# A change to a kernel

A Trainium2 kernel in raw Bass for eight cores. Each change is traced through the code before it is run; then its result is given, and at the end why.

## The inputs

From the reference program:

~~~python
kernel_name = 'mk_seq_preln_d1_jaxref_1024_773b11'
def setup_inputs(seed: int = 0):
    np.random.seed(seed)
    _w = jnp.asarray
    def _L0_attn_setup():
        import jax, jax.numpy as jnp
        import numpy as np
        key = jax.random.key(seed)
        ks = jax.random.split(key, 5)
        B, T, D = (4, 4096, 1024)
        x = jax.random.normal(ks[0], (B, T, D), dtype=jnp.float32)
        Wqkv = jax.random.normal(ks[1], (D, 3 * D), dtype=jnp.float32) * D ** (-0.5)
        bqkv = jax.random.normal(ks[2], (3 * D,), dtype=jnp.float32) * 0.02
        Wout = jax.random.normal(ks[3], (D, D), dtype=jnp.float32) * D ** (-0.5)
        bout = jax.random.normal(ks[4], (D,), dtype=jnp.float32) * 0.02
        return {'x': x, 'Wqkv': Wqkv, 'bqkv': bqkv, 'Wout': Wout, 'bout': bout}
    _L0_attn_in = _L0_attn_setup()
    def _L0_ffn_setup():
        import jax, jax.numpy as jnp
        import numpy as np
        LN_EPS = 1e-05
        def layer_norm(x, g, b):
            mu = jnp.mean(x, axis=-1, keepdims=True)
            var = jnp.mean(jnp.square(x - mu), axis=-1, keepdims=True)
            return (x - mu) * jax.lax.rsqrt(var + LN_EPS) * g + b
        def ternary_quant(w):
            scale = 1.0 / jnp.clip(jnp.mean(jnp.abs(w)), 1e-05)
            wq = jnp.clip(jnp.round(w * scale), -1.0, 1.0) / scale
            return w + jax.lax.stop_gradient(wq - w)
        key = jax.random.key(seed)
        ks = jax.random.split(key, 3)
        dim, hidden = (1024, 4096)
        B, S = (8, 1024)
        x = jax.random.normal(ks[0], (B, S, dim), dtype=jnp.float32)
        w1 = jax.random.normal(ks[1], (hidden, dim), dtype=jnp.float32) * 0.02
        w2 = jax.random.normal(ks[2], (dim, hidden), dtype=jnp.float32) * 0.02
        return {'x': x, 'ln1_g': jnp.ones((dim,), jnp.float32), 'ln1_b': jnp.zeros((dim,), jnp.float32), 'w1': w1, 'b1': jnp.zeros((hidden,), jnp.float32), 'ln2_g': jnp.ones((hidden,), jnp.float32), 'ln2_b': jnp.zeros((hidden,), jnp.float32), 'w2': w2, 'b2': jnp.zeros((dim,), jnp.float32)}
    _L0_ffn_in = _L0_ffn_setup()
    _d = {
        "L0_attn_x": _L0_attn_in["x"],
        "L0_attn_Wqkv": _L0_attn_in["Wqkv"],
        "L0_attn_bqkv": _L0_attn_in["bqkv"],
        "L0_attn_Wout": _L0_attn_in["Wout"],
        "L0_attn_bout": _L0_attn_in["bout"],
        "L0_ffn_ln1_g": _L0_ffn_in["ln1_g"],
        "L0_ffn_ln1_b": _L0_ffn_in["ln1_b"],
        "L0_ffn_w1": _L0_ffn_in["w1"],
        "L0_ffn_b1": _L0_ffn_in["b1"],
        "L0_ffn_ln2_g": _L0_ffn_in["ln2_g"],
        "L0_ffn_ln2_b": _L0_ffn_in["ln2_b"],
        "L0_ffn_w2": _L0_ffn_in["w2"],
        "L0_ffn_b2": _L0_ffn_in["b2"],
    }
    _x0 = _d["L0_attn_x"]
    _d["L0_attn_x"] = jax.random.normal(jax.random.fold_in(jax.random.key(seed), 1), (8, 4096, 1024), dtype=_x0.dtype)
    del _x0
    return _d
~~~

## The kernel

This version passes the check below. Parts that the changes do not touch are left out, as marked.

~~~python
import numpy as np
import ml_dtypes
from contextlib import ExitStack
from itertools import islice
import concourse.bass as bass
import concourse.mybir as mybir
from concourse.bass_utils import run_bass_kernel_spmd
F32 = mybir.dt.float32
BF16 = mybir.dt.bfloat16
FP8 = mybir.dt.float8e4
I8 = mybir.dt.int8
AF = mybir.ActivationFunctionType
ALU = mybir.AluOpType
AX = mybir.AxisListType
D = 1024
# ... lines 16 to 18 left out
C_BQ = 0
# ... lines 20 to 33 left out
    def inc(self, inst, k=1):
        inst.then_inc(self.h, k)
        self.n += k
        return inst
def build_program(T):
    NT = T // 128
    NG = NT // 4
    nc = bass.Bass("TRN2", target_bir_lowering=False)
    x_d = nc.dram_tensor("x", [T, D], F32, kind="ExternalInput").ap()
# ... lines 43 to 59 left out
    def sb(name, shape, dtype):
        return es.enter_context(nc.sbuf_tensor(name, shape, dtype))
    with nc.sbuf_tensor("z1T", [128, 8 * T], BF16) as z1T:
        pass
    with nc.sbuf_tensor("hold_z", [128, 4 * T], F32) as hold_z:
        pass
    s1t = sb("s1t", [128, 16 * 256], BF16)
    s2t = sb("s2t", [128, 16 * 256], BF16)
    sb("pad_z23", [128, 2 * 8 * 512], BF16)
# ... lines 69 to 74 stand in the diff
    cols = sb("cols_sb", [128, N_COLS], F32)
    gb4 = sb("gb4", [128, 160], BF16)
    cst = sb("cst", [128, 4], F32)
# ... lines 78 to 81 left out
    kst = sb("kst", [128, 12], F32)
# ... lines 83 to 85 left out
    def sbA(name, shape, dtype):
        return esA.enter_context(nc.sbuf_tensor(name, shape, dtype))
# ... lines 88 to 91 left out
    with nc.sbuf_tensor("kb4", [128, 4 * D], F32) as kb4:
        pass
    wq = sbA("wq", [128, 8 * D], BF16)
    with nc.sbuf_tensor("hold_o", [128, 3 * D], F32) as hold_o:
# ... lines 96 to 99 left out
    with nc.sbuf_tensor("brow", [1, 2 * D], F32) as brow:
# ... lines 101 to 119 left out
    r82 = sbB("r82", [128, 2 * 512], I8)
# ... lines 121 to 132 left out
    rowsb = sbC("rowsb", [128, D], F32)
# ... lines 134 to 139 left out
    with nc.sbuf_tensor("hsum", [128, 256], F32) as hsum:
# ... lines 141 to 144 left out
    tps = p1.enter_context(nc.psum_tensor("tps", [128, D], BF16))
    mis = p1.enter_context(nc.psum_tensor("mis", [128, 512], F32))
    kvps = [p1.enter_context(nc.psum_tensor(f"kvps{i}", [128, D], F32)) for i in range(3)]
    p1.close()
    p2 = ExitStack()
    q0ps = p2.enter_context(nc.psum_tensor("q0ps", [128, 512], F32))
    p2.enter_context(nc.psum_tensor("pad_mis2", [128, 512], F32))
    q1ps = p2.enter_context(nc.psum_tensor("q1ps", [128, 512], F32))
    with nc.psum_tensor("zt2", [128, 1024], BF16) as zt2:
        pass
    q2ps = p2.enter_context(nc.psum_tensor("q2ps", [128, 512], F32))
    patt = [p2.enter_context(nc.psum_tensor(f"patt{i}", [128, D], F32)) for i in range(2)]
    p2.close()
    qps = [q0ps, q1ps, q2ps]
    p3 = ExitStack()
    with nc.psum_tensor("zt3", [128, 1024], BF16) as zt3:
# ... lines 161 to 166 stand in the diff
    p3.close()
    y1p = [y1p0, y1p1]
    def S(name):
        return Sem(nc, es, name)
# ... lines 171 to 176 stand in the diff
    kwl = [S(f"kwl{i}") for i in range(8)]
    vwl = [S(f"vwl{i}") for i in range(8)]
    wql = S("wql"); wol = [S(f"wol{i}") for i in range(2)]
    idl = S("idl"); coll = S("coll"); bkl = S("bkl"); bkm = S("bkm"); bkd = S("bkd"); boutl = S("boutl")
    b2l = S("b2l"); sell = S("sell")
    cini = S("cini"); gbd = S("gbd")
    bnd = S("bnd"); lsd = S("lsd"); h1d = S("h1d"); tpd = S("tpd"); hev = S("hev")
    kvm = S("kvm"); kve = S("kve"); knd = S("knd"); pd = S("pd"); acd = S("acd")
    wca = S("wca"); mrd = S("mrd"); mmm = S("mmm"); msc = S("msc"); q1d = S("q1d")
    kvf = S("kvf"); q0e = S("q0e"); wsd = S("wsd")
    qmm = S("qmm"); qrd = S("qrd"); nad = S("nad"); qnm = S("qnm"); qns = S("qns")
    atm = S("atm"); xbd = S("xbd"); x2d = S("x2d"); rsd = S("rsd"); r2d = S("r2d"); qev = S("qev"); qtd = S("qtd")
    q2d = S("q2d")
    y1d = S("y1d"); gld = S("gld"); sqd = S("sqd"); aqd = S("aqd"); h4d = S("h4d"); asd = S("asd")
    smm = S("smm"); vr2 = S("vr2"); sd2 = S("sd2"); y2d = S("y2d"); od = S("od")
    xnl = [S(f"xnl{i}") for i in range(2)]
    gsd = S("gsd"); grd = S("grd"); znd = S("znd"); ztd = S("ztd"); zad = S("zad")
    td = S("td"); ssd = S("ssd"); y2r = S("y2r")
    xb2 = S("xb2"); csm = S("csm"); rwd = S("rwd"); bcm = S("bcm"); cbd = S("cbd")
# ... lines 196 to 227 left out
    assert sorted(round_pos) == list(range(NQ1)) and sum(w[0] == "m2" for w in wseq) == 32
    assert wstep[round_seq[0]] >= STEP_M1 + 3 and STEP_M2 + 1 < NT
    def held_done(*buffers):
# ... lines 231 to 238 stand in the diff
    def w2_src(r):
        return w2t_d[r * 128:(r + 1) * 128, :]
    def w1_dst(i):
        c, qd = i // 4, i % 4
        return w1q[:, c * H + qd * 1024:c * H + (qd + 1) * 1024]
# ... lines 244 to 253 stand in the diff
            return w1_src(i)[:, hh * 512:(hh + 1) * 512]
        r, hh = (h - N1H) // 2, h % 2
        return w2_src(r)[:, hh * 512:(hh + 1) * 512]
    def half_dst(h):
        if h < N1H:
            i, hh = NQ1 + h // 2, h % 2
            return w1_dst(i)[:, hh * 512:(hh + 1) * 512]
# ... lines 261 to 266 stand in the diff
    def rows(dram, t):
        return dram[t * 128:(t + 1) * 128, :]
# ... lines 269 to 278 left out
    def qpsum(s, e):
        if s == 0 and 2 <= e < 6:
            return patt[(e - 2) // 2][:, (e % 2) * 512:(e % 2 + 1) * 512]
        return qps[e % 2 if s == 0 else (8 * s + e - 8) % 3][:, :]
# ... lines 283 to 298 left out
    def xnslot(n):
        o = ZIN * 2048 + (n % 2) * D
        return hold_z[:, o:o + D]
    def zrow(n):
        if n < 4:
# ... lines 304 to 310 stand in the diff
    def zmoving(slot, c):
        return z1T[:, slot * 4096 + c * 512:slot * 4096 + (c + 1) * 512]
# ... lines 313 to 316 left out
    def w2blk(r, hh):
        o = hh * 16384 + r * 512
# ... lines 319 to 361 left out
    with es, nc.Block() as block:
        @block.sync
        def _(sy):
            def load_x(n):
                xl[n % 4].inc(sy.dma_start(out=xslot(n), in_=rows(x_d, n % NT)), 16)
            def store_x2(t):
                sy.wait_ge(x2d.h, t + 1)
                x2s[t % 4].inc(sy.dma_start(out=rows(x2_d, t), in_=xslot(NT + t)), 16)
            def load_xn(n):
                if n < 2:
                    sy.wait_ge(qmm.h, 8 * (ZIN + 1))
                else:
                    sy.wait_ge(znd.h, n - 1)
                xnl[n % 2].inc(sy.dma_start(out=xnslot(n), in_=rows(x2_d, n)), 16)
# ... lines 376 to 378 left out
            sy.wait_ge(kwl[6].h, 16)
            load_x(3)
            for j in range(NT):
                sy.wait_ge(h1d.h, j + 1)
                if j < 4:
                    sy.wait_ge((vwl[1], vwl[3], vwl[5], vwl[7])[j].h, 16)
                load_x(j + 4)
                if j == 2:
                    sy.wait_ge(bkm.h, 2)
                    sy.wait_ge(vwl[6].h, 16)
                    for n in range(4):
# ... lines 390 to 404 stand in the diff
            load_xn(5)
# ... lines 406 to 412 stand in the diff
                g = k // 4
                if k % 4 == 0 and g + 1 < NG:
                    load_xn(4 * g + 6)
                    load_xn(4 * g + 7)
                sy.wait_ge(od.h, k + 1)
                ost[t % 4].inc(sy.dma_start(out=rows(out_d, t), in_=x2slot(t)), 16)
                if t + 4 < NT:
                    sy.wait_ge(ost[t % 4].h, 16 * (t // 4 + 1))
                    x2l[t % 4].inc(sy.dma_start(out=x2slot(t), in_=rows(x2_d, t + 4)), 16)
                if k % 4 == 3 and g + 2 < NG:
                    load_xn(4 * g + 8)
                    load_xn(4 * g + 9)
            for k in range(4):
                sy.wait_ge(ost[k].h, 16 * (NT // 4))
        @block.gpsimd
        def _(gp):
            for c in range(8):
                kwl[c].inc(gp.dma_start(out=wkv[:, c * 2 * D:c * 2 * D + D],
# ... lines 431 to 435 left out
            def accumulate(u):
                gp.wait_ge(pd.h, u + 1)
                gp.wait_ge(acd.h, u + 1)
                acd.inc(gp.tensor_tensor(out=acc[:, :], in0=acc[:, :], in1=vbuf(u),
                                         op=ALU.add))
            for j in range(NT):
                if j >= 1:
                    accumulate(j - 1)
                if 22 <= j < 26:
                    gp.wait_ge(wca.h, held_done(j - 22))
                    for c in (2 * (j - 22), 2 * (j - 22) + 1):
                        wql.inc(gp.dma_start(out=wq[:, c * D:(c + 1) * D],
                                             in_=wqkv_d[c * 128:(c + 1) * 128, 0:D]), 16)
                if j == 29:
                    gp.wait_ge(wca.h, held_done(4, 5, 6))
                    for c in range(6):
                        wol[0].inc(gp.dma_start(out=wout[:, c * D:(c + 1) * D],
                                                in_=wout_d[c * 128:(c + 1) * 128, :]), 16)
            accumulate(NT - 1)
            gp.wait_ge(acd.h, NT + 1)
            for c in range(6, 8):
                wol[1].inc(gp.dma_start(out=wout[:, c * D:(c + 1) * D],
                                        in_=wout_d[c * 128:(c + 1) * 128, :]), 16)
            def xb(t):
# ... lines 460 to 466 stand in the diff
                gp.wait_ge(qrd.h, 8 * s + e + 1)
                b = sq[:, (e % 2) * 512:(e % 2 + 1) * 512]
                if e == 0:
                    if s >= 1:
                        gp.wait_ge(qnm.h, s)
                    nad.inc(gp.tensor_copy(out=nacc[:, :], in_=b))
                else:
                    gp.wait_ge(nad.h, 7 * s + e)
                    nad.inc(gp.tensor_tensor(out=nacc[:, :], in0=nacc[:, :], in1=b,
# ... lines 476 to 478 left out
            xb(0)
            for e in range(4, 7):
# ... lines 481 to 492 stand in the diff
                    k = 32 * g + m
                    gp.wait_ge(sqd.h, k + 1)
                    a = accq[:, (g % 2) * 512:(g % 2 + 1) * 512]
                    b = sqb[:, (m % 2) * 512:(m % 2 + 1) * 512]
                    if m == 0:
                        if g >= 2:
                            gp.wait_ge(smm.h, g - 1)
                        aqd.inc(gp.tensor_copy(out=a, in_=b))
                    else:
                        gp.wait_ge(aqd.h, k)
                        aqd.inc(gp.tensor_tensor(out=a, in0=a, in1=b, op=ALU.add))
                if g == 0:
                    gp.wait_ge(cbd.h, 2)
                for t in range(4) if g == 0 else ():
                    gp.wait_ge(x2l[t % 4].h, 16 * (t // 4 + 1))
                    xb2.inc(gp.tensor_tensor(out=x2slot(t), in0=x2slot(t),
                                             in1=beta2b[:, :], op=ALU.add))
        @block.scalar
        def _(sc):
# ... lines 512 to 529 left out
            def consume(i):
# ... lines 531 to 544 left out
                else:
                    col = ch if kind == "m1" else 32 + ch
                    junk = wplace(i)
                    if i not in ring_of:
                        junk = jk[:, :]
                        sc.drain()
                    wca.inc(sc.activation(out=junk, in_=wplace(i), func=AF.Abs,
                                          accum_out=wpart[:, col:col + 1]))
                    if i not in ring_of:
                        sc.drain()
# ... lines 555 to 557 left out
            def h1_norm(n):
# ... lines 559 to 562 left out
                h1d.inc(sc.activation(out=h1[:, (n % 2) * D:(n % 2 + 1) * D], in_=xslot(n),
                                      func=AF.Identity, scale=st[:, 15:16],
                                      bias=st[:, 13:14]))
            def k_norm(j):
# ... lines 567 to 570 left out
                sc.drain()
# ... lines 572 to 584 left out
            for n in range(3, 6):
                ln_std(n, 1.0, cst[:, 0:1])
# ... lines 587 to 589 left out
            ln_std(6, 1.0, cst[:, 0:1])
# ... lines 591 to 593 left out
            for j in range(NK, NT):
                if NK < j < NT - 3:
                    ln_std(j + 3, 1.0, cst[:, 0:1])
                k_norm(j)
                if NK < j < NT - 3:
# ... lines 599 to 618 stand in the diff
                ps = qpsum(s, e)
                src = ps
                if s % 2 == 1:
                    src = ps.rearrange("p (r k) -> p r k", r=4)
                if s >= 1:
                    sc.wait_ge(atm.h, 4 * (s - 1) + e // 2 + 1)
                    qev.inc(sc.activation(out=qchunk(s, e), in_=src, func=AF.Identity,
                                          bias=cols[:, C_BQ + e:C_BQ + e + 1]))
# ... lines 627 to 630 left out
                elif s >= 1 and e == 0:
                    sc.wait_ge(nad.h, 7 * s)
                elif s >= 1:
                    sc.wait_ge(qnm.h, s)
                qrd.inc(sc.activation(out=sq[:, (e % 2) * 512:(e % 2 + 1) * 512],
                                      in_=ps, func=AF.Square,
                                      bias=cols[:, C_BQ + e:C_BQ + e + 1]))
            def z_std(s):
# ... lines 639 to 642 left out
                gsd.inc(sc.activation(out=wpart[:, 4 * s:4 * s + 4], in_=var, func=AF.Sqrt,
                                      scale=1.0 + EPS, bias=cst[:, 1:2]))
            def z_norm(n):
                g = n // 4
                sc.wait_ge(xnl[n % 2].h, 16 * (n // 2 + 1))
                sc.wait_ge(grd.h, g + 1)
                if n == 0:
                    sc.wait_ge(knd.h, NT)
                if n % 4 >= 2:
                    sc.wait_ge(ztd.h, n - 1)
                elif g >= 1:
                    sc.wait_ge(asd.h, 32 * g)
                    sc.wait_ge(h4d.h, 32 * g)
                    sc.wait_ge(sqd.h, 32 * g)
                znd.inc(sc.activation(out=zrow(n), in_=xnslot(n), func=AF.Identity,
                                      scale=wpart[:, n:n + 1],
                                      bias=wpart[:, 32 + n:33 + n]))
            def z_evac(n):
                sc.wait_ge(ztd.h, n + 1)
                src = zbank(n)
                for c in range(8):
                    last = sc.activation(out=zcol(n, c), in_=src[:, c * 128:(c + 1) * 128],
                                         func=AF.Identity,
                                         scale=cols[:, C_G1 + c:C_G1 + c + 1],
                                         bias=cols[:, C_B1L + c:C_B1L + c + 1])
                zad.inc(last)
# ... lines 669 to 675 left out
            for t in range(NT):
# ... lines 677 to 679 left out
                elif (t - 1) // 4 + 1 < NG:
                    q_chunk((t - 1) // 4 + 1, 2 * ((t - 1) % 4) + 1)
                if t == 0:
                    for h in range(3, 7):
# ... lines 684 to 689 stand in the diff
                                          in_=first32(qtr[:, :], 4), func=AF.Sqrt))
                    if s >= 1:
# ... lines 692 to 708 stand in the diff
                if k >= 2:
                    sc.wait_ge(aqd.h, k - 1)
# ... lines 711 to 713 left out
            def gelu(k):
# ... lines 715 to 717 left out
                    sc.wait_ge(asd.h, k - 3)
                gld.inc(sc.activation(out=h4r[:, (m % 4) * 512:(m % 4 + 1) * 512],
# ... lines 720 to 725 stand in the diff
                gelu(k)
            for g in range(NG):
                for m in range(32):
                    k = 32 * g + m
                    if k >= 2:
# ... lines 731 to 736 stand in the diff
                    z_norm(n)
                    z_norm(n + 1)
                    z_evac(n)
                    z_norm(n + 2)
# ... lines 741 to 743 left out
                if g + 1 < NG:
                    if g == 0:
                        z_std(NG - 1)
                    z_evac(n + 1)
                    z_norm(n + 3)
                    z_evac(n + 2)
                    z_evac(n + 3)
                    sc.drain()
                    sc.activation(out=kst[:, 0:1], in_=cst[:, 2:3], func=AF.Gelu,
                                  bias=cst[:, 2:3])
        @block.tensor
        def _(te):
            def transposes(j):
# ... lines 757 to 760 left out
                for c in range(8):
                    mm = te.transpose(out=tps[:, c * 128:(c + 1) * 128],
# ... lines 763 to 765 left out
            def kv_part(j, v, c):
                ps = kvps[kv_pos[j, v] % 3]
                for hh in range(2):
                    w0 = c * 2 * D + v * D + hh * 512
                    mm = te.matmul(out=ps[:, hh * 512:(hh + 1) * 512],
# ... lines 771 to 774 left out
            def kv_mm(j, v):
# ... lines 776 to 778 left out
                for c in range(8):
                    mm = kv_part(j, v, c)
# ... lines 781 to 787 left out
            def bias_rows(v):
                for k in range(2):
                    o = v * D + k * 512
                    mm = te.matmul(out=kvps[1 + v][:, k * 512:(k + 1) * 512],
# ... lines 792 to 806 left out
            for c in range(2, 8):
                te.wait_ge(kwl[c].h, 16)
                for u in range(NK):
                    mm = kv_part(u, 0, c)
                    if c == 7:
                        kvm.inc(mm)
            for c in range(8):
                te.wait_ge(vwl[c].h, 16)
                for u in range(NK):
                    if c == 0:
                        te.wait_ge(kve.h, u + 1)
                    mm = kv_part(u, 1, c)
# ... lines 819 to 831 left out
            def q_mm(s, e):
# ... lines 833 to 837 left out
                if k in (8, 9):
                    te.wait_ge(qrd.h, k - 1)
                elif k >= 11:
                    te.wait_ge(qrd.h, k - 2)
                elif k in (6, 7):
                    te.wait_ge(qrd.h, k - 5)
                for c in range(8):
                    mm = te.matmul(out=qpsum(s, e),
                                   lhsT=wq[:, c * D + e * 128:c * D + (e + 1) * 128],
                                   rhs=zmoving(s, c),
                                   start=(c == 0), stop=(c == 7))
                qmm.inc(mm)
# ... lines 850 to 861 stand in the diff
                                           tile_position=(0, 32 * j), skip_group_check=True)
                if r1 == 32:
# ... lines 864 to 871 stand in the diff
                    te.wait_ge(gld.h, 8 * n)
                zs, dst = zrow(n), zbank(n)
                for c in range(8):
                    mm = te.transpose(out=dst[:, c * 128:(c + 1) * 128],
                                      in_=zs[:, c * 128:(c + 1) * 128],
                                      identity=identb[:, :])
                ztd.inc(mm)
            def query_norms(s):
                te.wait_ge(qrd.h, 8 * s + 8)
                te.wait_ge(nad.h, 7 * s + 7)
                for k, part in ((0, nacc[:, :]), (1, sq[:, 512:1024])):
                    for j in range(4):
                        mm = te.matmul(out=mis[32 * j:32 * j + 32, 128:256],
# ... lines 885 to 887 left out
                qnm.inc(mm)
            def attn(s, i):
                t = 4 * s + i
                if t >= 2:
                    te.wait_ge(x2d.h, t - 1)
                if t == 0:
                    te.wait_ge(qrd.h, 6)
                for c in range(8):
# ... lines 896 to 898 left out
                    elif i == 0:
                        te.wait_ge(qev.h, 8 * (s - 1) + c + 1)
                    for hh in range(2):
                        mm = te.matmul(out=patt[t % 2][:, hh * 512:(hh + 1) * 512],
                                       lhsT=qblock(s, c, i),
                                       rhs=wout[:, c * D + hh * 512:c * D + (hh + 1) * 512],
                                       start=(c == 0), stop=(c == 7))
                atm.inc(mm)
# ... lines 907 to 910 left out
            for e in range(8):
                mm = te.matmul(out=mis[:, 8 + e:9 + e], lhsT=acc[:, e * 128:(e + 1) * 128],
                               rhs=onesf[:, 0:1], start=True, stop=True)
            kvf.inc(mm)
            q_mm(0, 6)
# ... lines 916 to 924 stand in the diff
                    q_mm(s + 1, 2 * i)
                    if i == 0:
# ... lines 927 to 938 stand in the diff
                    te.wait_ge(zad.h, 4 * g + 4)
# ... lines 940 to 946 stand in the diff
                    mm = te.matmul(out=y1p[m % 2][:, :],
                                   lhsT=w1q[:, c * H + m * 128:c * H + (m + 1) * 128],
                                   rhs=zmoving(ZT, c),
                                   start=(c == 0), stop=(c == 7))
                y1d.inc(mm)
            def product(g, p, u):
# ... lines 953 to 958 left out
                elif p == 2:
# ... lines 960 to 962 left out
                elif p == 4 and u == 0:
# ... lines 964 to 970 left out
                for r in range(16):
                    mm = te.matmul(out=pbank(p, u), lhsT=left(p, r, u), rhs=right(p, r),
# ... lines 973 to 975 left out
            def statistics(g):
                te.wait_ge(aqd.h, 32 * g + 32)
                te.wait_ge(asd.h, 32 * g + 32)
                for k, acc_g in ((0, accs), (1, accq)):
                    for j in range(4):
                        mm = te.matmul(out=mis[32 * j:32 * j + 32,
# ... lines 982 to 987 left out
            def y2_mm(g, i):
# ... lines 989 to 993 left out
                for m in range(32):
                    if i == 0:
                        te.wait_ge(h4d.h, 32 * g + m + 1)
                    if m == 16:
                        z_transposes(4 + i)
                    for hh in range(2):
                        mm = te.matmul(out=y2p[t % 2][:, hh * 512:(hh + 1) * 512],
                                       lhsT=h4T[:, m * 512 + i * 128:m * 512 + (i + 1) * 128],
                                       rhs=w2blk(m, hh),
                                       start=(m == 0), stop=(m == 31))
                y2d.inc(mm)
            zround = [(1, 1), (2, 1), (4, 1), (6, 1)]
# ... lines 1006 to 1013 stand in the diff
                                mm = te.matmul(out=y2p[1 - part][:, hh * 512:(hh + 1) * 512],
                                               lhsT=selb[:, part * 128:(part + 1) * 128],
                                               rhs=rowsb[:, hh * 512:(hh + 1) * 512],
                                               start=True, stop=True)
                            bcm.inc(mm)
# ... lines 1019 to 1024 left out
                for p, u in pseq:
# ... lines 1026 to 1028 left out
                    if (p, u) in zround and g + 1 < NG:
                        z_transposes(4 * g + 4 + zround.index((p, u)))
        @block.vector
        def _(dv):
# ... lines 1033 to 1036 left out
            cini.inc(dv.drain())
            def stats(n):
# ... lines 1039 to 1042 left out
                dv.drain()
                bnd.inc(dv.bn_aggr(out=st[:, 12:14], in_=st[:, 0:12]))
            def rstd(n):
# ... lines 1046 to 1048 left out
                dv.drain()
# ... lines 1050 to 1052 left out
            def stats_a1(n):
                dv.wait_ge(xl[n % 4].h, 16 * (n // 4 + 1))
# ... lines 1055 to 1090 left out
            def product(j):
# ... lines 1092 to 1094 left out
                dv.drain()
# ... lines 1096 to 1098 left out
            def means(j):
                for w, at, last in ((0, STEP_M1, m1_last), (1, STEP_M2, m2_last)):
# ... lines 1101 to 1104 left out
                    if j == at + 2 or (j == NT and at + 2 == NT):
# ... lines 1106 to 1109 left out
                        dv.drain()
                        msc.inc(dv.reciprocal(out=mc[:, 2 * w + 1:2 * w + 2],
                                              in_=mc[:, 2 * w:2 * w + 1]))
                        dv.drain()
# ... lines 1114 to 1135 left out
            for j in range(NK, NT):
# ... lines 1137 to 1150 left out
                if j == 4:
# ... lines 1152 to 1154 left out
                    for k0, c0 in ((0, C_G2), (2, C_B2L)):
                        src = cols[:, c0:c0 + 32]
                        dv.tensor_copy(out=g3[:, :, k0], in_=src)
                        dv.drain()
# ... lines 1159 to 1167 left out
            def stats_x2(t):
                st = stA[:, (t % 4) * 16:(t % 4 + 1) * 16]
                xs = xslot(NT + t)
                dv.bn_stats(out=st[:, 0:6], in_=xs[:, 0:512])
                dv.bn_stats(out=st[:, 6:12], in_=xs[:, 512:1024])
                dv.drain()
                bnd.inc(dv.bn_aggr(out=sB[:, 2 * t:2 * t + 2], in_=st[:, 0:12]))
            def z_factors(s):
# ... lines 1176 to 1179 left out
                dv.drain()
# ... lines 1181 to 1183 left out
            def clip2(h):
                dv.wait_ge(r2d.h, h + 1)
# ... lines 1186 to 1192 stand in the diff
                t = 4 * s + i
                dv.wait_ge(atm.h, t + 1)
                dv.wait_ge(xbd.h, t + 1)
                x2d.inc(dv.scalar_tensor_tensor(
                    out=xslot(NT + t), in0=patt[t % 2][:, :],
                    scalar=qst[:, (s % 2) * 8 + 4 + i:(s % 2) * 8 + 5 + i],
                    in1=xslot(NT + t), op0=ALU.mult, op1=ALU.add))
                dv.drain()
            def weight_sum(p, q):
                f = slice(q * 2048, (q + 1) * 2048)
                b12, b21, b22 = (w2q[:, a:a + 8192] for a in (16384, 8192, 24576))
                out, in0, in1 = {5: (t1w, b12, w2q[:, 0:8192]), 7: (t3w, b22, b12),
                                 6: (t2w, b22, t1w), 4: (t4w, b21, t2w)}[p]
                last = dv.tensor_tensor(out=out[:, f], in0=in0[:, f], in1=in1[:, f],
                                        saturate=False, op=ALU.subtract)
                if q == 3:
                    td.inc(last)
                    dv.drain()
            def q0_evac(e):
                dv.wait_ge(qmm.h, e + 1)
# ... lines 1213 to 1223 left out
            dv.drain()
# ... lines 1225 to 1230 left out
            dv.drain()
# ... lines 1232 to 1237 left out
            for t in range(NT):
                s, i = t // 4, t % 4
                if i == 0:
                    for h in halves[t][:1]:
                        clip2(h)
                    dv.wait_ge(qnm.h, s + 1)
                    qtd.inc(dv.transpose(out=qtr[:, :], in_=mis[:, 128:256]))
                    for h in halves[t][1:2]:
                        clip2(h)
                    dv.wait_ge(qns.h, s + 1)
# ... lines 1248 to 1258 stand in the diff
                        clip2(h)
                stats_x2(t)
                for h in halves[t][2:]:
                    clip2(h)
                if i == 1 and s >= 1:
# ... lines 1264 to 1271 stand in the diff
                hr = h4r[:, (m % 4) * 512:(m % 4 + 1) * 512]
                dv.wait_ge(gld.h, k + 1)
# ... lines 1274 to 1283 left out
                if g == 0 and m == first:
                    dv.wait_ge(zad.h, 4)
# ... lines 1286 to 1291 left out
            def tail(g, i):
# ... lines 1293 to 1299 left out
                dv.drain()
# ... lines 1301 to 1303 left out
            def moments(g):
# ... lines 1305 to 1307 left out
                dv.drain()
# ... lines 1309 to 1312 left out
                dv.drain()
                dv.tensor_tensor(out=sv[:, 8:12], in0=sv[:, 0:4], in1=sv[:, 0:4],
                                 op=ALU.mult)
                dv.drain()
                vr2.inc(dv.tensor_tensor(out=sv[:, 12:16], in0=sv[:, 4:8], in1=sv[:, 8:12],
                                         op=ALU.subtract))
            def factors(g):
# ... lines 1320 to 1322 left out
                dv.drain()
# ... lines 1324 to 1327 left out
                dv.drain()
            def constants(g, i):
# ... lines 1330 to 1334 left out
                dv.drain()
                dv.tensor_tensor(out=xs, in0=xs, in1=beta2b[:, :], op=ALU.add)
                dv.drain()
            def add_product(g, p, u):
                dv.wait_ge(y2d.h, y2_done(g - 1) + pseq.index((p, u)) + 1)
                for i, hh in reads[p, u]:
# ... lines 1341 to 1343 left out
                    xs = x2slot(i)[:, hh * 512:(hh + 1) * 512]
# ... lines 1345 to 1349 left out
                if p in (7, 3):
                    od.inc(dv.drain())
                else:
                    dv.drain()
# ... lines 1354 to 1362 stand in the diff
                                                 op0=ALU.mult))
                        dv.wait_ge(bcm.h, 2)
                        dv.wait_ge(b2l.h, 16)
                        cbd.inc(dv.scalar_tensor_tensor(out=beta2b[:, :], in0=y2p[0][:, :],
                                                        scalar=mc[:, 2:3], in1=beta2b[:, :],
                                                        op0=ALU.mult, op1=ALU.add))
                if g == 0:
                    dv.drain()
                    for q in range(3):
                        weight_sum(7, q)
                    moments(0)
                    weight_sum(7, 3)
                    factors(0)
                    z_factors(NG - 1)
                    tail(0, 0)
                    for q in range(3):
                        weight_sum(6, q)
# ... lines 1380 to 1387 left out
                dv.drain()
                ssd.inc(dv.tensor_tensor(out=s3d(s1t), in0=hq(0, 1), in1=hq(1, 1), op=ALU.add))
                dv.drain()
# ... lines 1391 to 1437 left out
def kernel(**inputs):
    per_core = _shard_inputs(inputs)
    T = per_core[0]["x"].shape[0]
# ... lines 1441 to 1443 left out
~~~

## The check

Each version is built for the chip and then run in the instruction-level simulator with its race detector on. The run must end, and the outputs must be finite and agree with the reference within bounds. A version can fail by a data race, a semaphore race, a deadlock, NaN or inf, wrong values, a read of memory that it has not written, or a refusal by the build. The simulator fills memory that was never written with NaN and refuses most reads of bytes that still belong to an earlier tile.

## Change 1, to the kernel above

~~~diff
--- before.py
+++ after.py
@@ -69,6 +69,8 @@
     t1w = sb("t1w", [128, 16 * 512], FP8)
     t2w = sb("t2w", [128, 16 * 512], FP8)
     t3w = sb("t3w", [128, 16 * 512], FP8)
+    with nc.sbuf_tensor("r8t", [128, 4 * 512], I8) as r8t:
+        pass
     t4w = sb("t4w", [128, 16 * 512], FP8)
     identb = sb("identb", [128, 128], BF16)
     onesf = sb("onesf", [128, 128], F32)
@@ -161,6 +163,8 @@
         pass
     y1p0 = p3.enter_context(nc.psum_tensor("y1p0", [128, 512], F32))
     p3.enter_context(nc.psum_tensor("pad_mis3", [128, 512], F32))
+    with nc.psum_tensor("zt4", [128, 1024], BF16) as zt4:
+        pass
     y1p1 = p3.enter_context(nc.psum_tensor("y1p1", [128, 512], F32))
     y2x = p3.enter_context(nc.psum_tensor("y2x", [128, 512], F32))
     y2p = [p3.enter_context(nc.psum_tensor(f"y2p{i}", [128, D], F32)) for i in range(2)]
@@ -171,6 +175,8 @@
     xl = [S(f"xl{i}") for i in range(4)]
     wl = [S(f"wl{i}") for i in range(4)]
     w2l = [S(f"w2l{i}") for i in range(7)]
+    wtl = [S(f"wtl{i}") for i in range(4)]
+    xel = [S(f"xel{i}") for i in range(2)]
     x2s = [S(f"x2s{i}") for i in range(4)]
     x2l = [S(f"x2l{i}") for i in range(4)]
     ost = [S(f"ost{i}") for i in range(4)]
@@ -231,8 +237,9 @@
         return max(round_pos[held[b]] for b in buffers) + 1
     N1H = 2 * (32 - NQ1)
     NH = N1H + 2 * 32
-    halves = [list(range(3 * t, min(3 * t + 3, NH))) for t in range(NT)]
-    assert 3 * (NT - 2) >= NH
+    NHT = NH - 4
+    halves = [list(range(3 * t, min(3 * t + 3, NHT))) for t in range(NT)]
+    assert 3 * (NT - 4) >= NHT
     def w1_src(i):
         c, qd = i // 4, i % 4
         return w1t_d[c * 128:(c + 1) * 128, qd * 1024:(qd + 1) * 1024]
@@ -244,10 +251,19 @@
     def wslot(s):
         return wst[:, s * 1024:(s + 1) * 1024]
     def w2slot(h):
+        if h >= NHT:
+            o = 6 * 2048 + (h - NHT) * 512
+            return hold_z[:, o:o + 512]
         r = h % 7
         if r < 3:
             return wst2[:, r * 512:(r + 1) * 512]
         return hold_z[:, (r - 3) * 512:(r - 2) * 512]
+    def w2sem(h):
+        return (wtl[h - NHT].h, 16) if h >= NHT else (w2l[h % 7].h, 16 * (h // 7 + 1))
+    def r8slot(h):
+        if h >= NHT:
+            return r8t[:, (h - NHT) * 512:(h - NHT + 1) * 512]
+        return r82[:, (h % 2) * 512:(h % 2 + 1) * 512]
     def half_src(h):
         if h < N1H:
             i, hh = NQ1 + h // 2, h % 2
@@ -261,6 +277,9 @@
         k = h - N1H
         return w2blk(k // 2, k % 2)
     def xslot(n):
+        if n >= 2 * NT - 2:
+            o = 5 * 2048 + (n - 2 * NT + 2) * D
+            return hold_z[:, o:o + D]
         return xr[:, (n % 4) * D:(n % 4 + 1) * D]
     def x2slot(t):
         return x2r[:, (t % 4) * D:(t % 4 + 1) * D]
@@ -304,7 +323,7 @@
             return z1T[:, 4096 + n * D:4096 + (n + 1) * D]
         return h4r[:, (n % 2) * D:(n % 2 + 1) * D]
     def zbank(n):
-        return zt2 if n < 4 else zt3
+        return (zt2, zt3, zt4, zt2)[n] if n < 4 else zt3
     def zcol(n, c):
         o = ZT * 4096 + c * 512 + (n % 4) * 128
         return z1T[:, o:o + 128]
@@ -390,15 +409,18 @@
                         wl[n].inc(sy.dma_start(out=wslot(n), in_=w1_src(wseq[n][1])), 16)
             for t in range(NT):
                 store_x2(t)
-                if t + 4 < NT:
+                if t + 6 < NT:
                     sy.wait_ge(x2s[t % 4].h, 16 * (t // 4 + 1))
                     sy.wait_ge(bnd.h, NT + t + 1)
                     load_x(NT + t + 4)
-                if t == 20:
-                    load_xn(0)
-                    load_xn(1)
-                if t in (28, 29):
-                    load_xn(t - 26)
+                if t in (12, 18):
+                    load_xn(2 * (t // 18))
+                    load_xn(2 * (t // 18) + 1)
+                if t in (22, 24):
+                    sy.wait_ge(qmm.h, 8 * 6)
+                    k = (t - 22) // 2
+                    xel[k].inc(sy.dma_start(out=xslot(2 * NT - 2 + k),
+                                            in_=rows(x_d, NT - 2 + k)), 16)
             for k in range(4):
                 sy.wait_ge(x2s[k].h, 16 * (NT // 4))
             load_xn(4)
@@ -406,7 +428,7 @@
             sy.wait_ge(bnd.h, 2 * NT)
             for t in range(4):
                 x2l[t].inc(sy.dma_start(out=x2slot(t), in_=rows(x2_d, t)), 16)
-            sy.wait_ge(ztd.h, 4)
+            sy.wait_ge(atm.h, NT)
             sell.inc(sy.dma_start(out=selb[:, :], in_=sel_d.ap()), 16)
             b2l.inc(sy.dma_start(out=beta2b[:, :], in_=b2_d.broadcast_to([128, D])), 16)
             for k, t in enumerate(stores):
@@ -460,7 +482,10 @@
                 n = NT + t
                 if t == 0:
                     gp.wait_ge(boutl.h, 16)
-                gp.wait_ge(xl[n % 4].h, 16 * (n // 4 + 1))
+                if t >= NT - 2:
+                    gp.wait_ge(xel[t - NT + 2].h, 16)
+                else:
+                    gp.wait_ge(xl[n % 4].h, 16 * (n // 4 + 1))
                 xbd.inc(gp.tensor_tensor(out=xslot(n), in0=xslot(n), in1=boutb[:, :],
                                          op=ALU.add))
             def norm_add(s, e):
@@ -481,12 +506,14 @@
                 norm_add(0, e)
             for t in range(NT):
                 s, i = t // 4, t % 4
-                if t + 1 < NT:
+                if t + 1 < NT and t != NT - 5:
                     xb(t + 1)
                 if s + 1 < NG:
                     norm_add(s + 1, 2 * i)
                     if i < 3:
                         norm_add(s + 1, 2 * i + 1)
+                if t == NT - 5:
+                    xb(t + 1)
             gp.wait_ge(xbd.h, NT)
             for g in range(NG):
                 for m in range(32):
@@ -599,20 +626,24 @@
                     h1_norm(j + 3)
                 for i in of_step[j]:
                     consume(i)
+            z_at = (15, 17, 21, 23)
             def load_w2(h):
-                w2l[h % 7].inc(sc.dma_start(out=w2slot(h), in_=half_src(h)), 16)
+                (wtl[h - NHT] if h >= NHT else w2l[h % 7]).inc(
+                    sc.dma_start(out=w2slot(h), in_=half_src(h)), 16)
             def round2(h):
-                sc.wait_ge(w2l[h % 7].h, 16 * (h // 7 + 1))
+                sc.wait_ge(*w2sem(h))
                 if h == N1H:
                     sc.wait_ge(msc.h, 2)
                 if h >= 2:
                     sc.wait_ge(q2d.h, h - 1)
                 k = 1 if h < N1H else 3
-                r2d.inc(sc.activation(out=r82[:, (h % 2) * 512:(h % 2 + 1) * 512],
+                r2d.inc(sc.activation(out=r8slot(h),
                                       in_=w2slot(h), func=AF.Identity,
                                       scale=mc[:, k:k + 1], bias=cst[:, 2:3]))
                 if h >= 1 and h + 6 < NH:
                     sc.wait_ge(r2d.h, h)
+                    if h + 6 == NHT:
+                        sc.wait_ge(qmm.h, 8 * 7)
                     load_w2(h + 6)
             def q_chunk(s, e):
                 sc.wait_ge(qmm.h, 8 * s + e + 1)
@@ -684,6 +715,8 @@
                         load_w2(h)
                 for h in halves[t][:1]:
                     round2(h)
+                if t == NT - 4:
+                    z_evac(0)
                 if i == 0:
                     sc.wait_ge(qtd.h, s + 1)
                     qns.inc(sc.activation(out=qst[:, (s % 2) * 8:(s % 2) * 8 + 4],
@@ -692,17 +725,12 @@
                         z_std(s - 1)
                 if s + 1 < NG:
                     q_chunk(s + 1, 2 * i)
-                elif i == 0:
-                    z_norm(0)
-                    z_norm(1)
-                elif i < 3:
-                    z_evac(i - 1)
-                    z_norm(i + 1)
-                else:
-                    z_evac(2)
-                    z_evac(3)
+                elif i > 0:
+                    z_evac(i)
                 for h in halves[t][1:]:
                     round2(h)
+                if t in z_at:
+                    z_norm(z_at.index(t))
             def square(k):
                 m = k % 32
                 sc.wait_ge(gld.h, k + 1)
@@ -720,6 +748,8 @@
                                       in_=y1p[m % 2][:, :], func=AF.Gelu,
                                       scale=mc[:, 0:1],
                                       bias=cols[:, C_B1F + m:C_B1F + m + 1]))
+            sc.drain()
+            sc.activation(out=kst[:, 0:1], in_=cst[:, 2:3], func=AF.Gelu, bias=cst[:, 2:3])
             sc.wait_ge(atm.h, NT)
             sc.wait_ge(msc.h, 1)
             for k in range(2):
@@ -731,6 +761,8 @@
                         gelu(k)
                     if m >= 1:
                         square(k - 1)
+                    if g == 0 and m in (2, 4, 6, 8):
+                        round2(NHT + m // 2 - 1)
                 square(32 * g + 31)
                 n = 4 * g + 4
                 if g + 1 < NG:
@@ -850,12 +882,13 @@
             def column_sums(r0, r1):
                 if r0 == 0:
                     te.wait_ge(gbd.h, 1)
-                    te.wait_ge(qrd.h, 8 * NG)
+                    te.wait_ge(x2d.h, NT)
                 for r in range(r0, r1, 4):
                     te.wait_ge(q2d.h, N1H + 2 * r + 8)
                     for hh in range(2):
                         for j in range(4):
-                            mm = te.matmul(out=qps[hh][32 * j:32 * j + 32, :],
+                            mm = te.matmul(out=y2p[0][32 * j:32 * j + 32,
+                                                      hh * 512:(hh + 1) * 512],
                                            lhsT=gb4[:, (r + j) * 4:(r + j) * 4 + 32],
                                            rhs=w2blk(r + j, hh),
                                            start=(r == 0), stop=(r == 28),
@@ -864,8 +897,10 @@
                     csm.inc(mm)
             def z_transposes(n):
                 te.wait_ge(znd.h, n + 1)
-                if n == 0:
-                    te.wait_ge(qrd.h, 8 * NG)
+                if n < 3:
+                    te.wait_ge(qrd.h, 8 * NG - 2 + n)
+                elif n == 3:
+                    te.wait_ge(zad.h, 1)
                 else:
                     te.wait_ge(zad.h, n)
                 if n >= 4 and n % 4 == 0:
@@ -916,9 +951,9 @@
             q_mm(0, 7)
             for t in range(NT):
                 s, i = t // 4, t % 4
-                if t == NT - 1:
-                    z_transposes(2)
-                    column_sums(24, 32)
+                if t == NT - 4:
+                    z_transposes(0)
+                if t == NT - 2:
                     z_transposes(3)
                 attn(s, i)
                 if s + 1 < NG:
@@ -927,12 +962,10 @@
                         query_norms(s)
                     q_mm(s + 1, 2 * i + 1)
                 elif i == 0:
-                    column_sums(0, 4)
                     query_norms(s)
-                    column_sums(4, 8)
-                elif t < NT - 1:
-                    z_transposes(i - 1)
-                    column_sums(8 * i, 8 * i + 8)
+                    z_transposes(1)
+                elif i == 1:
+                    z_transposes(2)
             def y1_mm(g, m):
                 k = 32 * g + m
                 if m == 0:
@@ -940,7 +973,6 @@
                 if k == 0:
                     te.wait_ge(q1d.h, NQ1)
                     te.wait_ge(q2d.h, N1H)
-                    te.wait_ge(rwd.h, 2)
                 if k >= 2:
                     te.wait_ge(gld.h, k - 1)
                 for c in range(8):
@@ -1006,8 +1038,10 @@
             for g in range(NG):
                 for m in range(32):
                     y1_mm(g, m)
-                    if g == 0 and m == 8:
-                        te.wait_ge(x2d.h, NT)
+                    if g == 0 and m == 12:
+                        column_sums(0, 32)
+                    if g == 0 and m == 16:
+                        te.wait_ge(rwd.h, 2)
                         te.wait_ge(sell.h, 16)
                         for part in range(2):
                             for hh in range(2):
@@ -1186,7 +1220,7 @@
                 if h == N1H:
                     dv.wait_ge(kvm.h, 2 * NT)
                 q2d.inc(dv.tensor_scalar(out=half_dst(h),
-                                         in0=r82[:, (h % 2) * 512:(h % 2 + 1) * 512],
+                                         in0=r8slot(h),
                                          scalar1=1.0, scalar2=-1.0, op0=ALU.min,
                                          op1=ALU.max, saturate=False))
             def residual(s, i):
@@ -1248,11 +1282,6 @@
                     dv.reciprocal(out=qst[:, (s % 2) * 8 + 4:(s % 2) * 8 + 8],
                                   in_=qst[:, (s % 2) * 8:(s % 2) * 8 + 4])
                     dv.drain()
-                if t == NT - 1:
-                    dv.wait_ge(csm.h, 1)
-                    for hh in range(2):
-                        rwd.inc(dv.tensor_copy(out=rowsb[:, hh * 512:(hh + 1) * 512],
-                                               in_=qps[hh][:, :]))
                 residual(s, i)
                 if i > 0:
                     for h in halves[t][:2]:
@@ -1264,8 +1293,6 @@
                     z_factors(s - 1)
                 if t == NT - 2:
                     weight_sum(5, 0)
-                if t == NT - 1:
-                    weight_sum(5, 1)
             def h4_chunk(g, m):
                 k = 32 * g + m
                 a = accs[:, (g % 2) * 512:(g % 2 + 1) * 512]
@@ -1354,9 +1381,16 @@
             for g in range(NG):
                 for m in range(32):
                     h4_chunk(g, m)
-                    if g == 0 and m in (14, 22):
-                        weight_sum(5, 2 + m // 22)
-                    if g == 0 and m == 9:
+                    if g == 0 and m in (3, 5, 7, 9):
+                        clip2(NHT + (m - 3) // 2)
+                    if g == 0 and m in (12, 21, 26):
+                        weight_sum(5, (12, 21, 26).index(m) + 1)
+                    if g == 0 and m == 12:
+                        dv.wait_ge(csm.h, 1)
+                        for hh in range(2):
+                            rwd.inc(dv.tensor_copy(out=rowsb[:, hh * 512:(hh + 1) * 512],
+                                                   in_=y2p[0][:, hh * 512:(hh + 1) * 512]))
+                    if g == 0 and m == 17:
                         dv.wait_ge(bcm.h, 1)
                         cbd.inc(dv.tensor_scalar(out=cs2b[:, :], in0=y2p[1][:, :],
                                                  scalar1=mc[:, 2:3], scalar2=None,
~~~

### Trace

1. Inventory, in diff order.
 - `r8t`: 2 KiB scratch allocated and released just before `t4w`, so it overlays `t4w`.
 - `zt4`: one-bank PSUM alias under `y1p1`.
 - Semaphores `wtl[4]` and `xel[2]` are added.
 - `NHT = NH - 4`: `halves` now excludes four tail halves.
 - `w2slot`, `w2sem`, `r8slot`: tail halves use `hold_z` at 6*2048 and `r8t`.
 - `xslot`: n >= 2*NT-2 goes to `hold_z` at 5*2048.
 - `zbank`: `(zt2, zt3, zt4, zt2)[n]`.
 - sync: the x reload stops at t+6, `load_xn` moves to t = 12 and 18, `xel` loads go at t = 22 and 24, and the `selb` and `b2` loads wait on `atm`.
 - gpsimd: `xb` waits on `xel` for the last two tiles, and `xb(NT-4)` comes after the `norm_add` calls.
 - scalar: `z_at`, `load_w2`, `round2`, evacuation order, a Gelu warm-up, and four `round2` calls in the MLP loop.
 - tensor: `column_sums` moves to `y2p[0]` at m == 12, the `z_transposes` waits and places change, and the broadcast moves to m == 16.
 - vector: `rwd` copies, tail `clip2`, and `weight_sum(5, q)` are moved.

2. Sizes. `x` is (8, 4096, 1024) on eight cores, so T = 4096, NT = 32 and NG = 8. `z1T` is 8*4096 bf16 = 64 KiB, and `hold_z` is 4*4096 fp32 = 64 KiB on the same bytes, since each is released at once. Slot s is 8 KiB: 4096 bf16 or 2048 fp32. `s1t`, `s2t`, `pad_z23` and `t1w`..`t4w` take 8+8+16+4*8 = 64 KiB over the same region. So `t4w`, and with it `r8t`, is slot 7.

3. Are slots 5 and 6 free when written? `xel` waits `qmm >= 48`, the end of `q_mm(5, 7)`, the last reader of slot 5 through `zmoving`. The first tail load waits `qmm >= 56`, the end of slot 6. `r8t` is first written after scalar has run `q_chunk(7, 7)`, which waits `qmm >= 64`. These three close.

4. `load_xn(0)` and `load_xn(1)` at t = 12 read x2 rows 0 and 1. The loop waits `x2s[t % 4]` after each store for t < 26, so those rows have landed. `load_xn(2)` at t = 18 waits `znd >= 1`, so it needs `z_norm(0)`, placed at scalar t = 15. `z_norm(0)` needs `grd >= 1`; `z_factors(0)` is called by vector at t = 5. Scalar and sync both get through here.

5. PSUM banks. p2: `q0ps` 0, pad 1, `q1ps` 2, `q2ps` 3 (`zt2` beneath it), `patt` 4-7. p3: `y1p0` 0 (`zt3` beneath it), pad 1, `y1p1` 2 (`zt4` beneath it), `y2x` 3, `y2p` 4-7. For s = 7 the q bank is (48+e) % 3: e=5 gives `q2ps`, e=6 `q0ps`, e=7 `q1ps`. `z_transposes(0)` into bank 3 waits `qrd >= 62`, which is e=5 read. n=1 waits 63 and n=2 waits 64, each matching its bank. n=3 reuses `zt2` after `zad >= 1`. The new waits fit.

6. Now the moved `z_norm` calls. `if t in z_at: z_norm(z_at.index(t))` with `z_at = (15, 17, 21, 23)` gives n=0 at 15, n=1 at 17, n=2 at 21 and n=3 at 23. The body of `z_norm` is untouched by the diff and printed whole:
 `if n % 4 >= 2: sc.wait_ge(ztd.h, n - 1)`.
 There is no condition on g. For n=0 and n=1 the branch is not taken, and `elif g >= 1` is false. For n=2 at scalar t = 21 the wait is `ztd >= 1`.

7. Who raises `ztd`? The one printed increment is `ztd.inc(mm)` at the end of `z_transposes`. The earliest call in the new tensor loop is `if t == NT - 4: z_transposes(0)`, at tensor t = 28. The other calls are at t = 28 (n=1), 29 (n=2), 30 (n=3), and later in the MLP phase.

8. Can tensor reach `z_transposes(0)` and finish it while scalar stands at t = 21? `z_transposes(0)` waits `qrd >= 8*8 - 2 + 0 = 62`. `qrd` is raised once per chunk, by the Square in `q_chunk(s, e)` on scalar. At scalar t, the two calls are `q_chunk(t//4 + 1, 2*(t%4))` and, one t later, the odd chunk through `(t - 1) // 4 + 1`. At t = 21 (s=5, i=1), scalar has issued `q_chunk(6, 2)`, and the next is `q_chunk(6, 3)` at t = 22. So `qrd` has reached 8*6 + 3 = 51 at most. The value 62 comes from `q_chunk(7, 5)`, issued at scalar t = 27.

9. So scalar t = 21 waits for `ztd >= 1`; that waits for tensor t = 28; that waits for `qrd >= 62`; that needs scalar t = 27, behind the blocked wait in scalar's own in-order stream. Tensor in fact stops earlier: `q_mm` with k >= 11 waits `qrd >= k - 2`, so k = 54 needs 52. This is a cycle, with no dependence on timing.

10. Could the old placement explain why the wait was harmless? Formerly `z_norm(2)` came right after `z_evac(0)`, which itself waits `ztd >= 1`, so the wait was already met. The move removed that predecessor. `z_norm(3)` at t = 23 would wait `ztd >= 2` and is blocked in the same way.

11. Remaining places. The tail rounds: scalar m = 2, 4, 6, 8 and vector clips at m = 3, 5, 7, 9. `round2(NHT+2)` at m = 6 needs `q2d >= NHT + 1`, from the clip at m = 3, already fed by `gelu(3)`; this ordering runs. `column_sums(0, 32)` after `y1_mm(0, 12)` needs `q2d >= NH`, given by the clip at m = 9, and `x2d >= NT` frees bank 4. Vector copies `y2p[0]` at m = 12, and the broadcast at m = 16 waits `rwd >= 2` before overwriting `y2p[0]`. `x2s` for stores 26 to 31 has up to two in flight per semaphore, but the only later wait is for the full total, 128.

12. Weighing: the slot, bank and tail-half changes examined are ordered by their waits, and no earlier fault appeared before scalar t = 21. The unchanged `sc.wait_ge(ztd.h, n - 1)` at t = 21 cannot be met on any schedule. The forecast is a deadlock in the attention loop, with scalar waiting on `ztd`, tensor on `qrd`, and the other engines stalled behind them.

Verdict before the run: it deadlocks (chance of passing: 3 in 100).

### Result

The version deadlocked.

~~~text
DeadlockException: Deadlock detected!
simulate(): machine quiescent with 5 timeline(s) still parked — deadlock:
  Core 0: ACT waits for PE, PE waits for ACT.
  Core 0: ACT is stuck at I-2866 (EventSemaphore, just before kernel.py:688): ztd (Sem209) is 0 and must be >= 1. PE I-7708 (Matmult, kernel.py:910) would add 1, but comes 185 instructions after I-7523, where PE is stuck; 31 more instructions would add to it.
  Core 0: PE is stuck at I-7523 (EventSemaphore, just before kernel.py:877): qrd (Sem181) is 51 and must be >= 52. ACT I-2872 (Activation, kernel.py:666) would add 1, but comes 6 instructions after I-2866, where ACT is stuck; 12 more instructions would add to it.
  Core 0: DVE is stuck at I-13786 (EventSemaphore, just before kernel.py:1222): r2d (Sem189) is 66 and must be >= 67. ACT I-2875 (Activation, kernel.py:640) would add 1, but comes 9 instructions after I-2866, where ACT is stuck; 21 more instructions would add to it.
  Core 0: SP is stuck at I-248 (EventSemaphore, just before kernel.py:385): bnd (Sem162) is 54 and must be >= 55. DVE I-13793 (BNStatsAggregate, kernel.py:1208) would add 1, but comes 7 instructions after I-13786, where DVE is stuck; 9 more instructions would add to it.
  Core 0: PL is stuck at I-791 (EventSemaphore, just before kernel.py:500): qrd (Sem181) is 51 and must be >= 52. ACT I-2872 (Activation, kernel.py:666) would add 1, but comes 6 instructions after I-2866, where ACT is stuck; 12 more instructions would add to it.
~~~

## Trying a fix

Steps 6 to 9 found it: ACT, in `z_norm(2)`, holds at `ztd` 0 of 1, while PE holds at `qrd` 51 of 52. For n < 4, `zrow(n)` gives each n its own row, so the repair drops that reuse wait for g = 0 and keeps it for `h4r`.

~~~diff
--- before.py
+++ after.py
@@ -680,5 +680,5 @@
                 if n == 0:
                     sc.wait_ge(knd.h, NT)
-                if n % 4 >= 2:
+                if g >= 1 and n % 4 >= 2:
                     sc.wait_ge(ztd.h, n - 1)
                 elif g >= 1:
~~~

With g = 0 the calls at t = 21 and 23 wait only on `xnl` and `grd`, both already reachable. Scalar then raises `qrd` to 62 before tensor t = 28 needs it. Rows 2 and 3 lie in slot 1, whose `q_mm(1, e)` reads ended before scalar's later `qmm` waits. The risk is a fault first reached in the last group or the moved tail work; the printed waits there look consistent. Chance of passing: 87 in 100.

The patched version passed the check.

The run confirms that the narrowed wait removes the deadlock and that the moved calls and tail work pass the check; the patched version was not run on a chip. The patch cures the fault: for g = 0 the wait protected no row, and for later groups it stays as it was. It gives up no part of the change, and the same line also frees `z_norm(3)` at t = 23.

## Why change 1 failed

The deciding rule comes from the code and the message: a wait inside a helper blocks everything behind it in that engine's in-order stream, so the awaited increment may not depend on that later work. Before change 1, `z_norm(2)` followed `z_evac(0)`, which waits `ztd >= 1` itself, and tensor's transposes did not need later scalar work. A chip would hang too (not run): the Trainium skill's page on debugging hangs names unsatisfiable semaphore waits as a cause.

The trace in hindsight. The forecast reached the real cause, and steps 6 to 9 decided it.

Step 4 rested on a left-out line, since `ZIN` is not printed. The result settles it: SP is parked on `bnd` in the t = 22 pass, beyond both early `load_xn` places. The definition of k in `q_mm` is also left out, and the message agrees with the value used. Step 11's tail rounds and `column_sums` order were not reached in the failing run; the patched version ran them and passed.

To carry over. When calls to a helper are moved earlier in one engine's stream, list every wait inside the helper, including the branches for other iterations, and check that each awaited increment does not depend on work later in that same stream.
